# Cross-engine ordering for reuse of the residual and FFN buffers in the hand-synchronised attention and FFN pipeline

A Trainium2 kernel in raw Bass, reviewed for correctness before it was run.

## The reference

~~~python
import numpy as np
import jax
import jax.numpy as jnp
def _softmax(x, axis=-1):
    return jax.nn.softmax(x, axis=axis)
def _gelu(x):
    return jax.nn.gelu(x, approximate=True)
def _silu(x):
    return jax.nn.silu(x)
def _sigmoid(x):
    return jax.nn.sigmoid(x)
def _layernorm(x, axis=-1, eps=1e-05):
    m = jnp.mean(x, axis=axis, keepdims=True)
    v = jnp.var(x, axis=axis, keepdims=True)
    return (x - m) / jnp.sqrt(v + eps)
def _scatter_add(tgt, idx, src, axis=0):
    return tgt.at[idx].add(src)
def _segment_sum(src, seg, n):
    return jax.ops.segment_sum(src, seg, n)
kernel_name = 'mk_xattn_ffn_d1_seqx_r4_ffe084'
def setup_inputs(seed: int=0):
    np.random.seed(seed)
    _w = jnp.asarray
    def _rec_inputs():
        import jax
        import jax.numpy as jnp
        _rk = jax.random.key(seed)
        x = -0.000125 + 0.9999 * jax.random.normal(jax.random.fold_in(_rk, 1), (16, 128, 1024), jnp.float32)
        _lenS = 128 - jax.random.randint(jax.random.fold_in(_rk, 7), (16,), 0, max(1, 128 // 4) + 1, jnp.int32)
        _lenS2 = 128 - jax.random.randint(jax.random.fold_in(_rk, 8), (16,), 0, max(1, 128 // 4) + 1, jnp.int32)
        _ctx_4096P = jax.random.normal(jax.random.fold_in(_rk, 11), (16, 16, 1024), jnp.float32)
        _ctx_4096c = jax.random.dirichlet(jax.random.fold_in(_rk, 511), 0.3 * jnp.ones((16,), jnp.float32), (16, 128))
        _ctx_4096t = jnp.einsum('bsk,bkd->bsd', _ctx_4096c, _ctx_4096P)
        _ctx_4096t = _ctx_4096t * jax.lax.rsqrt(jnp.mean(jnp.square(_ctx_4096t)) + 1e-12) * 0.953939
        ctx_4096 = -1.52775e-05 + 0.999936 * (_ctx_4096t + 0.3 * jax.random.normal(jax.random.fold_in(_rk, 611), (16, 128, 1024), jnp.float32))
        return (x, ctx_4096)
    x, ctx_4096 = _rec_inputs()
    def _L0_xattn_setup():
        import jax, jax.numpy as jnp
        import numpy as np
        H = 8
        C = 2
        def _autocorrelation(Q, K, V):
            B, L, D = Q.shape
            d = D // H
            q = Q.reshape(B, L, H, d).transpose(0, 2, 1, 3)
            k = K.reshape(B, L, H, d).transpose(0, 2, 1, 3)
            v = V.reshape(B, L, H, d).transpose(0, 2, 1, 3)
            qf = jnp.fft.fft(q, axis=2)
            kf = jnp.fft.fft(k, axis=2)
            corr = jnp.fft.ifft(qf * jnp.conj(kf), axis=2).real
            topk = int(C * np.log(L))
            w, idx = jax.lax.top_k(corr.transpose(0, 1, 3, 2), topk)
            w = jax.nn.softmax(w, axis=-1)
            pos = jnp.arange(L)[:, None]
            out = jnp.zeros_like(v)
            for i in range(topk):
                g = jnp.minimum(idx[:, :, None, :, i] + pos, L - 1)
                out = out + w[:, :, None, :, i] * jnp.take_along_axis(v, g, axis=2)
            return out.transpose(0, 2, 1, 3).reshape(B, L, D)
        key = jax.random.key(seed)
        k1, k2, k3 = jax.random.split(key, 3)
        B, L, D = (16, 128, 1024)
        Q = jax.random.normal(k1, (B, L, D), dtype=jnp.float32)
        K = jax.random.normal(k2, (B, L, D), dtype=jnp.float32)
        V = jax.random.normal(k3, (B, L, D), dtype=jnp.float32)
        return {'Q': Q, 'K': K, 'V': V}
    _L0_xattn_all = _L0_xattn_setup()
    _L0_xattn_in = {k: v for k, v in _L0_xattn_all.items() if k in ()}
    del _L0_xattn_all
    def _L0_ffn_setup():
        import jax, jax.numpy as jnp
        import numpy as np
        ALPHA = 32
        R = 16
        SCALING = ALPHA / R
        key = jax.random.key(seed)
        k1, k2, k3, k4 = jax.random.split(key, 4)
        B_, S, D = (4, 512, 1024)
        H, r, O = (8, R, 1024)
        x = jax.random.normal(k1, (B_, S, D), dtype=jnp.float32)
        A = jax.random.normal(k2, (H, r, D), dtype=jnp.float32) * 0.02
        Bm = jax.random.normal(k3, (H, O, r), dtype=jnp.float32) * 0.02
        Wr = jax.random.normal(k4, (H, D), dtype=jnp.float32) * 0.02
        br = jnp.zeros((H,), dtype=jnp.float32)
        return {'x': x, 'A': A, 'B': Bm, 'Wr': Wr, 'br': br}
    _L0_ffn_all = _L0_ffn_setup()
    _L0_ffn_in = {k: v for k, v in _L0_ffn_all.items() if k in ('A', 'B', 'Wr', 'br')}
    del _L0_ffn_all
    return {'x': x, 'ctx_4096': ctx_4096, 'L0_ffn_A': _L0_ffn_in['A'], 'L0_ffn_B': _L0_ffn_in['B'], 'L0_ffn_Wr': _L0_ffn_in['Wr'], 'L0_ffn_br': _L0_ffn_in['br']}
def reference(x, ctx_4096, L0_ffn_A, L0_ffn_B, L0_ffn_Wr, L0_ffn_br):
    import jax
    import jax.numpy as jnp
    def _L0_xattn_ref(Q, K, V):
        import jax, jax.numpy as jnp
        import numpy as np
        H = 8
        C = 2
        def _autocorrelation(Q, K, V):
            B, L, D = Q.shape
            d = D // H
            q = Q.reshape(B, L, H, d).transpose(0, 2, 1, 3)
            k = K.reshape(B, L, H, d).transpose(0, 2, 1, 3)
            v = V.reshape(B, L, H, d).transpose(0, 2, 1, 3)
            qf = jnp.fft.fft(q, axis=2)
            kf = jnp.fft.fft(k, axis=2)
            corr = jnp.fft.ifft(qf * jnp.conj(kf), axis=2).real
            topk = int(C * np.log(L))
            w, idx = jax.lax.top_k(corr.transpose(0, 1, 3, 2), topk)
            w = jax.nn.softmax(w, axis=-1)
            pos = jnp.arange(L)[:, None]
            out = jnp.zeros_like(v)
            for i in range(topk):
                g = jnp.minimum(idx[:, :, None, :, i] + pos, L - 1)
                out = out + w[:, :, None, :, i] * jnp.take_along_axis(v, g, axis=2)
            return out.transpose(0, 2, 1, 3).reshape(B, L, D)
        return _autocorrelation(Q, K, V)
    def _L0_ffn_ref(x, A, B, Wr, br):
        import jax, jax.numpy as jnp
        import numpy as np
        ALPHA = 32
        R = 16
        SCALING = ALPHA / R
        H = A.shape[0]
        router_logits = jnp.einsum('bsd,hd->bsh', x, Wr) + br
        scores = H * jax.nn.softmax(router_logits, axis=-1)
        low = jnp.einsum('bsd,hrd->bshr', x, A)
        out = jnp.einsum('bshr,hor,bsh->bso', low, B, scores)
        return SCALING * out
    x = x + _L0_xattn_ref(_layernorm(x, axis=-1), ctx_4096, ctx_4096)
    x = x + _L0_ffn_ref(_layernorm(x, axis=-1), L0_ffn_A, L0_ffn_B, L0_ffn_Wr, L0_ffn_br)
    return x
_drawn_inputs = setup_inputs
def setup_inputs(seed=0):
    import zlib
    import numpy as np
    out = dict(_drawn_inputs(seed))
    spreads = {'L0_ffn_br': (0.0, 0.1)}
    factors = {}
    for name, (base, spread) in spreads.items():
        noise = np.random.default_rng([zlib.crc32(name.encode()), seed]).standard_normal(out[name].shape)
        drawn = base * np.exp(spread * noise) if base else spread * noise
        out[name] = jnp.asarray(drawn.astype(out[name].dtype))
    for name, factor in factors.items():
        out[name] = (out[name] * factor).astype(out[name].dtype)
    return out
~~~

## The kernel before

This version failed with a data race:

~~~text
RaceCondition: Single-core race (core 0)
WRITE(x20) without proper synchronization with prior op READ(x20) which is Pool instruction #55, but this WRITE is only synchronized with Pool instructions through #54.
Prior Instruction I-1639 :  PL TensorTensor out=[dt.float32@X_set:R[Pool_tmp_1644][[16384, 128], [1, 512]]] in=[dt.float32@ffn_set:[[1024, 128], [1, 512]], dt.float32@x20_set:[[1024, 128], [1, 512]]] op=AluOpType.add  update:S[g_out]++1
Current Instruction I-2227 : DVE TensorTensor out=[dt.float32@x20_set:[[1024, 128], [1, 512]]] in=[dt.float32@pO_set:[[512, 128], [1, 512]], dt.float32@X_set:R[DVE_tmp_2232][[16384, 128], [1, 512]]] op=AluOpType.add  update:S[v_x2]++1
~~~

~~~python
from contextlib import ExitStack
import numpy as np
import concourse.bass as bass
from concourse import mybir
from concourse.alu_op_type import AluOpType as ALU
FP32 = mybir.dt.float32
FP32R = mybir.dt.float32r
ACT = mybir.ActivationFunctionType
AX = mybir.AxisListType
NSEQ, L, D = 16, 128, 1024
GW = 512
NT = GW // 128
NG = NSEQ * D // GW
HEADS, RANK = 8, 16
HR = HEADS * RANK
LOWN = HR + HEADS
DC = D // 128
GAIN = float(HEADS) * 32.0 / RANK
TOPK = int(2 * np.log(L))
EPS = 1e-5
NEG = -3.0e38
SLOTS = 4
FIRST = 5
LOOPS = 6
SETS = ["F", "G", "Gv", "C1", "C2", "D1", "D2", "D3", "D4", "I"]
def dft_matrices():
    n = np.arange(L)
    even = np.outer(np.arange(1, 64), n) * (2 * np.pi / L)
    odd = np.outer(2 * np.arange(64) + 1, n) * (np.pi / L)
    alt = (-1.0) ** n
    F = np.concatenate([np.ones((1, L)), np.cos(even), alt[None], -np.sin(even)])
    G = np.concatenate([np.cos(odd), -np.sin(odd)])
    Gv = G.copy()
    Gv[:, L - 1] -= G.sum(1)
    C1 = np.concatenate([np.ones((1, L)), 2 * np.cos(even), alt[None], 2 * np.cos(even)]) / L
    zero = np.zeros((1, L))
    C2 = np.concatenate([zero, 2 * np.sin(even), zero, -2 * np.sin(even)]) / L
    D1 = C1 / 2
    D2 = -C2 / 2
    D2[0] = 0.5
    D3 = np.concatenate([np.cos(odd), np.cos(odd)]) / L
    D4 = np.concatenate([-np.sin(odd), np.sin(odd)]) / L
    mats = dict(F=F.T, G=G.T, Gv=Gv.T, C1=C1, C2=C2, D1=D1, D2=D2, D3=D3, D4=D4, I=np.eye(L))
    return np.ascontiguousarray(np.concatenate([mats[k] for k in SETS], 1).astype(np.float32))
def build(nc, x, ctx, A, B, Wr, br, mats, out):
    es = ExitStack()
    with es:
        def sb(name, shape, dtype=FP32):
            return es.enter_context(nc.sbuf_tensor(name, shape, dtype))
        def ps(name, shape):
            return es.enter_context(nc.psum_tensor(name, shape, FP32))
        def sem(name):
            return es.enter_context(nc.semaphore(name))
        M_sb = sb("M_sb", [128, len(SETS) * L])
        M = {k: M_sb[:, i * L:(i + 1) * L] for i, k in enumerate(SETS)}
        SPLIT = ["F", "G", "Gv"]
        Mhl = [sb(f"M{p}", [128, len(SPLIT) * L], FP32R) for p in ("hi", "lo")]
        MS = {k: [m[:, i * L:(i + 1) * L] for m in Mhl] for i, k in enumerate(SPLIT)}
        X = sb("X", [128, NSEQ * D])
        CTX = [sb(f"CTX{i}", [128, D]) for i in range(2)]
        Chl = [[sb(f"C{p}{i}", [128, GW], FP32R) for p in ("hi", "lo")] for i in range(2)]
        q = [sb(f"q{i}", [128, GW]) for i in range(2)]
        K = [sb(f"K{i}", [128, GW]) for i in range(SLOTS)]
        Ks = [sb(f"Ks{i}", [128, GW]) for i in range(SLOTS)]
        V = [sb(f"V{i}", [128, GW]) for i in range(SLOTS)]
        Vs = [sb(f"Vs{i}", [128, GW]) for i in range(SLOTS)]
        QK = [sb(f"QK{i}", [128, 2, GW]) for i in range(2)]
        top8 = sb("top8", [128, NT, 8])
        ninth = sb("ninth", [128, NT, 8])
        left1 = sb("left1", [128, NT, L])
        left2 = [sb(f"left2{i}", [128, NT, L]) for i in range(2)]
        E = [sb(f"E{i}", [128, NT, L]) for i in range(2)]
        dtop = sb("dtop", [128, NT, TOPK])
        etop = sb("etop", [128, NT, TOPK])
        stop = sb("stop", [128, NT])
        lnsum = sb("lnsum", [128, NT])
        shift = [sb(f"shift{i}", [128, NT]) for i in range(2)]
        WT = [sb(f"WT{i}", [128, GW]) for i in range(2)]
        WThl = [[sb(f"WT{p}{i}", [128, GW], FP32R) for p in ("hi", "lo")] for i in range(2)]
        PW = [sb(f"PW{i}", [128, 4, GW]) for i in range(2)]
        x2 = [sb(f"x2{i}", [128, D]) for i in range(2)]
        xT = [sb(f"xT{i}", [128, GW]) for i in range(2)]
        ABT = sb("ABT", [128, DC, LOWN])
        BT = sb("BT", [128, D])
        BThl = [sb(f"BT{p}", [128, D], FP32R) for p in ("hi", "lo")]
        pw = [p[:, :, :].rearrange("p (a b) c -> p a (b c)", a=2) for p in PW]
        A_sb, W_sb = pw[0][:, 0, :], pw[0][0:HEADS, 1, :]
        B_sb = pw[1][:, 0, :].rearrange("p (h c r) -> p h c r", h=HEADS, r=RANK)
        B_by = pw[1][:, 1, :].rearrange("p (c h r) -> p c h r", h=HEADS, r=RANK)
        br_sb = sb("br_sb", [128, HEADS])
        amean = sb("amean", [128, 2])
        consts = sb("consts", [128, 3])
        ast = sb("ast", [128, 2, 6])
        st1 = sb("st1", [128, 2, 6])
        mv1 = [sb(f"mv1{i}", [128, 2]) for i in range(2)]
        nm1 = sb("nm1", [128, 2])
        rs1 = [sb(f"rs1{i}", [128, 2]) for i in range(2)]
        st2 = sb("st2", [128, 2, 6])
        mv2 = sb("mv2", [128, 2])
        ve2 = sb("ve2", [128, 1])
        rs2 = sb("rs2", [128, 1])
        lraw = sb("lraw", [128, HEADS])
        lg = sb("lg", [128, HEADS])
        lmax = sb("lmax", [128, 1])
        le = sb("le", [128, HEADS])
        lsum = sb("lsum", [128, 1])
        lrec = sb("lrec", [128, 1])
        sc = sb("sc", [128, HEADS])
        z = sb("z", [128, HEADS, RANK])
        ffn = sb("ffn", [128, D])
        zThl = [sb(f"zT{p}", [128, 128], FP32R) for p in ("hi", "lo")]
        pKV = ps("pKV", [128, GW])
        pQ = ps("pQ", [128, GW])
        pC = ps("pC", [128, NT, L])
        pT = ps("pT", [128, GW])
        pWc = ps("pWc", [128, GW])
        pWn = ps("pWn", [128, GW])
        pO = ps("pO", [128, GW])
        pL = ps("pL", [128, GW])
        pLow, pZ = pL[:, 0:LOWN], pL[:, 256:384]
        d_mat, d_w = sem("d_mat"), sem("d_w")
        d_x = [sem(f"d_x{i}") for i in range(2)]
        d_ctx = [sem(f"d_ctx{i}") for i in range(2)]
        d_ks = [sem(f"d_ks{i}") for i in range(SLOTS)]
        d_vs = [sem(f"d_vs{i}") for i in range(SLOTS)]
        d_out = sem("d_out")
        t_setup, t_K, t_Q, t_V, t_C, t_WT, t_Wc, t_Wn, t_O, t_XT, t_low, t_zT, t_F = (
            sem("t_" + n) for n in "setup K Q V C WT Wc Wn O XT low zT F".split())
        a_setup, a_q, a_K, a_V, a_etop, a_ln, a_E, a_left, a_F, a_WT, a_WThi, a_Chi, a_XT, a_le, a_zT = (
            sem("a_" + n) for n in "setup q K V etop ln E left F WT WThi Chi XT le zT".split())
        v_setup, v_stat, v_stats, v_QK, v_top, v_left1, v_nine, v_left2, v_dtop, v_stop, v_shift0, v_shift = (
            sem("v_" + n) for n in "setup stat stats QK top left1 nine left2 dtop stop shift0 shift".split())
        v_PW, v_x2, v_st, v_mv2, v_lraw, v_lmax, v_lg, v_lrec, v_sc, v_z, v_zTlo, v_BT, v_M, v_prep, v_init, v_apart = (
            sem("v_" + n) for n in "PW x2 st mv2 lraw lmax lg lrec sc z zTlo BT M prep init apart".split())
        g_B, g_Clo, g_WTlo, g_out, g_setup, g_rsa, g_rs1, g_W, g_rsb, g_rs2 = (sem("g_" + n) for n in "B Clo WTlo out setup rsa rs1 W rsb rs2".split())
        block = es.enter_context(nc.Block())
        class At:
            def __init__(self, j, off):
                self.j, self.off = j, off
                self.half = off % 2
                self.r2, self.r4 = off % 2, off % 4
                self.seq_r2 = off // 2 % 2
            def __sub__(self, lag):
                return At(self.j, self.off - lag)
            def exists(self):
                return not isinstance(self.j, int) or 0 <= SLOTS * self.j + self.off < NG
            def count(self, each=1, more=0):
                return self.j * (SLOTS * each) + ((self.off + 1) * each + more)
            def seqs(self, each=1, more=0):
                return self.j * (SLOTS // 2 * each) + ((self.off // 2 + 1) * each + more)
            def turns(self, each):
                return self.j * each + (self.off // SLOTS + 1) * each
            def seq(self):
                return self.j * (SLOTS // 2) + self.off // 2
            def col(self, half=0):
                return self.j * (SLOTS // 2 * D) + (self.off // 2 * D + half * GW)
        def wait(eng, semaphore, value):
            if not isinstance(value, int) or value > 0:
                eng.wait_ge(semaphore, value)
        def wait_apart(eng, semaphore, value):
            wait(eng, semaphore, value)
            if not isinstance(value, int):
                eng.sem_inc(v_apart, 1)
        def split_product(bank, left, right):
            (lh, ll), (rh, rl) = left, right
            nc.tensor.matmul(bank, lh, rh, start=True, stop=False)
            nc.tensor.matmul(bank, lh, rl, start=False, stop=False)
            return nc.tensor.matmul(bank, ll, rh, start=False, stop=True)
        def slots(eng, one_slot, setup={}):
            for s in range(-1, FIRST):
                if s in setup:
                    setup[s]()
                one_slot(At(0, s))
            with eng.Fori(0, LOOPS) as j:
                for k in range(SLOTS):
                    one_slot(At(j, FIRST + k))
            for s in range(FIRST, NG + 5 - SLOTS * LOOPS):
                one_slot(At(LOOPS, s))
        cols = [slice(h * GW, (h + 1) * GW) for h in range(2)]
        tiles = [slice(t * 128, (t + 1) * 128) for t in range(NT)]
        @block.sync
        def _(sp):
            sp.dma_start(X[:, 0:D], x[0]).then_inc(d_x[0], 16)
            sp.dma_start(M_sb[:, :], mats).then_inc(d_mat, 16)
            sp.dma_start(CTX[0][:, :], ctx[0]).then_inc(d_ctx[0], 16)
            sp.dma_start(X[:, D:2 * D], x[1]).then_inc(d_x[1], 16)
            sp.dma_start(CTX[1][:, :], ctx[1]).then_inc(d_ctx[1], 16)
            sp.dma_start(A_sb, A.rearrange("h r d -> (h r) d")).then_inc(d_w, 16)
            sp.dma_start(W_sb, Wr).then_inc(d_w, 16)
            sp.dma_start(br_sb[:, :], br.partition_broadcast(128)).then_inc(d_w, 16)
            sp.dma_start(B_sb.rearrange("p h c r -> p h (c r)"),
                         B.rearrange("h (p c) r -> p h (c r)", p=128)).then_inc(d_w, 16)
            def slot(s):
                if s.exists():
                    r = s.r4
                    wait(sp, a_K, s.count())
                    sp.dma_start(Ks[r][1:64, :], K[r][65:128, :]).then_inc(d_ks[r], 16)
                    sp.dma_start(Ks[r][64:128, :], K[r][0:64, :]).then_inc(d_ks[r], 16)
                    sp.dma_start(Ks[r][0:1, :], CTX[s.seq_r2][127:128, cols[s.half]]).then_inc(d_ks[r], 16)
                    wait(sp, a_V, s.count())
                    sp.dma_start(Vs[r][0:64, :], V[r][64:128, :]).then_inc(d_vs[r], 16)
                    sp.dma_start(Vs[r][64:128, :], V[r][0:64, :]).then_inc(d_vs[r], 16)
                nxt = s - (-4)
                if s.half == 1 and s.exists() and nxt.exists():
                    r = s.seq_r2
                    sp.dma_start(X[:, bass.ds(nxt.col(), D)],
                                 x[bass.ds(nxt.seq(), 1)].rearrange("a p d -> (a p) d")).then_inc(d_x[r], 16)
                    for g in (s - 1, s):
                        wait(sp, d_ks[g.r4], g.turns(48))
                    sp.dma_start(CTX[r][:, :],
                                 ctx[bass.ds(nxt.seq(), 1)].rearrange("a p d -> (a p) d")).then_inc(d_ctx[r], 16)
                f = s - 5
                if f.half == 1 and f.exists():
                    wait(sp, g_out, f.seqs(2))
                    sp.dma_start(out[bass.ds(f.seq(), 1)].rearrange("a p d -> (a p) d"),
                                 X[:, bass.ds(f.col(), D)]).then_inc(d_out, 16)
            slots(sp, slot)
            sp.wait_ge(d_out, 16 * NSEQ)
        @block.tensor
        def _(pe):
            mm = nc.tensor.matmul
            def weights():
                pe.wait_ge(v_setup, 1)
                for u in range(DC // 2):
                    bank = (pT, pO)[u % 2]
                    wait(pe, a_setup, u - 1)
                    for c in (2 * u, 2 * u + 1):
                        at, to = slice(c * 128, (c + 1) * 128), c % 2 * LOWN
                        nc.tensor.transpose(bank[:, to:to + HR], A_sb[:, at], M["I"])
                        last = nc.tensor.transpose(bank[:, to + HR:to + LOWN], W_sb[:, at],
                                                   M["I"][0:HEADS, 0:HEADS])
                    last.then_inc(t_setup, 1)
                pe.wait_ge(g_B, 1)
                for u in range(2):
                    bank = (pT, pO)[u]
                    wait(pe, a_setup, DC // 2 + u - 1)
                    for c in range(4):
                        last = nc.tensor.transpose(bank[:, tiles[c]], B_by[:, 4 * u + c, :, :].rearrange("p h r -> p (h r)"),
                                                   M["I"])
                    last.then_inc(t_setup, 1)
                wait(pe, a_setup, DC // 2 + 2)
                pe.wait_ge(v_BT, 2)
            def slot(s):
                c, g, h, e, f = s - 1, s - 2, s - 3, s - 4, s - 5
                if e.exists():
                    wait(pe, v_x2, e.count())
                    for t in range(NT):
                        at = e.half * GW + t * 128
                        last = nc.tensor.transpose(pO[:, tiles[t]], x2[e.seq_r2][:, at:at + 128], M["I"])
                    last.then_inc(t_XT, 1)
                if s.exists():
                    ctx_halves = [m[:, :] for m in Chl[s.r2]]
                    wait(pe, g_Clo, s.count())
                    wait(pe, a_V, s.count(1, -1))
                    split_product(pKV[:, :], MS["F"], ctx_halves).then_inc(t_K, 1)
                if c.exists():
                    wait(pe, v_QK, c.count(2))
                    wait(pe, a_E, c.count(2, -2))
                    for t in range(NT):
                        mm(pC[:, t, :], QK[c.r2][:, 0, tiles[t]], M["C1"], start=True, stop=False)
                        last = mm(pC[:, t, :], QK[c.r2][:, 1, tiles[t]], M["C2"], start=False, stop=True)
                    last.then_inc(t_C, 1)
                if g.exists():
                    wait(pe, g_W, g.count(2))
                    for t in range(NT):
                        last = nc.tensor.transpose(pT[:, tiles[t]], E[g.r2][:, t, :], M["I"])
                    last.then_inc(t_WT, 1)
                if e.exists():
                    wait(pe, a_XT, e.count())
                    if e.half == 0:
                        wait(pe, v_zTlo, e.seqs(1, -1))
                    for t in range(NT):
                        chunk = e.half * NT + t
                        last = mm(pLow, xT[e.r2][:, tiles[t]], ABT[:, chunk, :],
                                  start=(chunk == 0), stop=(chunk == DC - 1))
                    if e.half == 1:
                        last.then_inc(t_low, 1)
                if h.exists():
                    for p, name in enumerate(("D1", "D2", "D3", "D4")):
                        wait(pe, v_PW, h.count(4, p - 3))
                        last = mm(pO[:, :], M[name], PW[h.r2][:, p, :], start=(p == 0), stop=(p == 3))
                    last.then_inc(t_O, 1)
                if f.half == 1 and f.exists():
                    wait(pe, v_zTlo, f.seqs())
                    if h.exists():
                        wait(pe, v_PW, h.count(4))
                    for b, bank in enumerate((pWc, pWn)):
                        split_product(bank[:, :], [m[:, :] for m in zThl], [m[:, cols[b]] for m in BThl])\
                            .then_inc(t_F, 1)
                if s.exists():
                    wait(pe, a_q, s.count())
                    wait(pe, v_QK, s.count(2, -2))
                    mm(pQ[:, :], M["F"], q[s.r2][:, :], start=True, stop=True).then_inc(t_Q, 1)
                    wait(pe, a_K, s.count())
                    split_product(pKV[:, :], MS["Gv"], ctx_halves).then_inc(t_V, 1)
                if g.exists():
                    w_halves = [m[:, :] for m in WThl[g.r2]]
                    wait(pe, g_WTlo, g.count())
                    if f.half == 1 and f.exists():
                        wait(pe, a_F, f.seqs(2, -1))
                    split_product(pWc[:, :], MS["F"], w_halves).then_inc(t_Wc, 1)
                    if f.half == 1 and f.exists():
                        wait(pe, a_F, f.seqs(2))
                    split_product(pWn[:, :], MS["G"], w_halves).then_inc(t_Wn, 1)
                if e.half == 1 and e.exists():
                    wait(pe, v_z, e.seqs())
                    nc.tensor.transpose(pZ, z[:, :, :].rearrange("p h r -> p (h r)"), M["I"]).then_inc(t_zT, 1)
            pe.wait_ge(d_mat, 16)
            pe.wait_ge(v_M, 2)
            slots(pe, slot, {2: weights})
        @block.scalar
        def _(act):
            act.preload_act_table_set("natural_log_exp_and_others")
            def weights():
                for u in range(DC // 2):
                    act.wait_ge(t_setup, u + 1)
                    act.copy(ABT[:, 2 * u:2 * u + 2, :],
                             (pT, pO)[u % 2][:, 0:2 * LOWN].rearrange("p (c n) -> p c n", c=2)).then_inc(a_setup, 1)
                for u in range(2):
                    act.wait_ge(t_setup, DC // 2 + u + 1)
                    act.copy(BT[:, :].rearrange("k (p c) -> k c p", c=DC)[:, 4 * u:4 * u + 4, :],
                             (pT, pO)[u][:, :].rearrange("k (c p) -> k c p", c=4)).then_inc(a_setup, 1)
            def slot(s):
                c, g, e, f, n = s - 1, s - 2, s - 4, s - 5, s - (-1)
                if f.half == 1 and f.exists():
                    wait(act, t_zT, f.seqs())
                    act.copy(zThl[0][:, :], pZ).then_inc(a_zT, 1)
                if e.exists():
                    wait(act, t_XT, e.count())
                    act.copy(xT[e.r2][:, :], pO[:, :]).then_inc(a_XT, 1)
                if s.exists():
                    wait(act, t_K, s.count())
                    act.copy(K[s.r4][:, :], pKV[:, :]).then_inc(a_K, 1)
                if n.exists():
                    if n.half == 0:
                        wait(act, d_ctx[n.seq_r2], n.turns(16))
                    act.copy(Chl[n.r2][0][:, :], CTX[n.seq_r2][:, cols[n.half]]).then_inc(a_Chi, 1)
                if g.exists():
                    wait(act, t_WT, g.count())
                    act.copy(WThl[g.r2][0][:, :], pT[:, :]).then_inc(a_WThi, 1)
                    act.copy(WT[g.r2][:, :], pT[:, :]).then_inc(a_WT, 1)
                if c.exists():
                    wait(act, v_dtop, c.count())
                    act.activation(etop[:, :, :], dtop[:, :, :], ACT.Exp).then_inc(a_etop, 1)
                if e.half == 1 and e.exists():
                    wait(act, v_lg, e.seqs())
                    act.activation(le[:, :], lg[:, :], ACT.Exp, accum_out=lsum[:, :]).then_inc(a_le, 1)
                if c.exists():
                    wait(act, v_stop, c.count())
                    act.activation(lnsum[:, :], stop[:, :], ACT.Ln).then_inc(a_ln, 1)
                for u in range(2):
                    if c.exists():
                        wait(act, v_shift, c.count())
                        for t in (2 * u, 2 * u + 1):
                            last = act.activation(E[c.r2][:, t, :], pC[:, t, :], ACT.Exp,
                                                  bias=shift[c.r2][:, t:t + 1])
                        last.then_inc(a_E, 1)
                        for t in (2 * u, 2 * u + 1):
                            last = act.activation(left2[c.r2][:, t, :], left2[c.r2][:, t, :], ACT.Exp,
                                                  bias=shift[c.r2][:, t:t + 1])
                        last.then_inc(a_left, 1)
                if f.half == 1 and f.exists():
                    for b in range(2):
                        wait(act, t_F, f.seqs(2, b - 1))
                        act.copy(ffn[:, cols[b]], (pWc, pWn)[b][:, :]).then_inc(a_F, 1)
                if s.exists():
                    wait(act, t_V, s.count())
                    act.copy(V[s.r4][:, :], pKV[:, :]).then_inc(a_V, 1)
                if n.exists():
                    wait(act, g_rs1, n.seqs())
                    act.activation(q[n.r2][:, :], X[:, bass.ds(n.col(n.half), GW)], ACT.Identity,
                                   bias=rs1[n.seq_r2][:, 1:2], scale=rs1[n.seq_r2][:, 0:1]).then_inc(a_q, 1)
            slots(act, slot, {2: weights})
        @block.gpsimd
        def _(pool):
            def slot(s):
                c, g, h, f, n = s - 1, s - 2, s - 3, s - 5, s - (-1)
                if n.exists():
                    hi, lo = Chl[n.r2]
                    wait(pool, a_Chi, n.count())
                    pool.tensor_tensor(lo[:, :], CTX[n.seq_r2][:, cols[n.half]], hi[:, :].bitcast(FP32),
                                       ALU.subtract).then_inc(g_Clo, 1)
                if g.exists():
                    hi, lo = WThl[g.r2]
                    wait(pool, a_WT, g.count())
                    pool.tensor_tensor(lo[:, :], WT[g.r2][:, :], hi[:, :].bitcast(FP32),
                                       ALU.subtract).then_inc(g_WTlo, 1)
                if n.half == 0 and n.exists():
                    mv, rs = mv1[n.seq_r2], rs1[n.seq_r2]
                    wait(pool, v_stats, n.seqs())
                    pool.tensor_tensor(nm1[:, 0:1], mv[:, 0:1], consts[:, 1:2], ALU.mult).then_inc(g_rsa, 1)
                    pool.tensor_tensor(nm1[:, 1:2], mv[:, 1:2], consts[:, 2:3], ALU.add).then_inc(g_rsa, 1)
                    wait(pool, g_rsa, n.seqs(3, -1))
                    pool.tensor_tensor(rs[:, 0:1], nm1[:, 1:2], consts[:, 0:1], ALU.pow).then_inc(g_rsa, 1)
                    wait(pool, g_rsa, n.seqs(3))
                    pool.tensor_tensor(rs[:, 1:2], nm1[:, 0:1], rs[:, 0:1], ALU.mult).then_inc(g_rs1, 1)
                if c.exists():
                    for u in range(2):
                        at = slice(2 * u, 2 * u + 2)
                        wait(pool, a_left, c.count(2, u - 1))
                        pool.tensor_tensor(E[c.r2][:, at, :], E[c.r2][:, at, :], left2[c.r2][:, at, :],
                                           ALU.subtract).then_inc(g_W, 1)
                if h.half == 1 and h.exists():
                    wait(pool, v_mv2, h.seqs())
                    pool.tensor_tensor(ve2[:, :], mv2[:, 1:2], consts[:, 2:3], ALU.add).then_inc(g_rsb, 1)
                    wait(pool, g_rsb, h.seqs())
                    pool.tensor_tensor(rs2[:, :], ve2[:, :], consts[:, 0:1], ALU.pow).then_inc(g_rs2, 1)
                if f.half == 1 and f.exists():
                    for b in range(2):
                        wait(pool, a_F, f.seqs(2, b - 1))
                        pool.tensor_tensor(X[:, bass.ds(f.col(b), GW)], ffn[:, cols[b]],
                                           x2[f.seq_r2][:, cols[b]], ALU.add).then_inc(g_out, 1)
            for i, value in enumerate((-0.5, -1.0, EPS)):
                pool.memset(consts[:, i:i + 1], value).then_inc(g_setup, 1)
            pool.wait_ge(g_setup, 3)
            def weights():
                pool.wait_ge(d_w, 64)
                pool.tensor_copy(B_by.rearrange("p c h r -> p h c r"), B_sb).then_inc(g_B, 1)
            slots(pool, slot, {1: weights})
        @block.vector
        def _(dve):
            def weights():
                dve.wait_ge(d_w, 64)
                done = 0
                for rows, m in ((HR, A_sb), (HEADS, W_sb)):
                    dve.bn_stats(ast[0:rows, 0, :], m[:, cols[0]]).then_inc(v_prep, 1)
                    dve.bn_stats(ast[0:rows, 1, :], m[:, cols[1]]).then_inc(v_prep, 1)
                    dve.wait_ge(v_prep, done + 2)
                    dve.bn_aggr(amean[0:rows, :], ast[0:rows, :, :]).then_inc(v_prep, 1)
                    dve.wait_ge(v_prep, done + 3)
                    dve.tensor_scalar(m[:, :], m[:, :], amean[0:rows, 0:1], None, ALU.subtract).then_inc(v_prep, 1)
                    done += 4
                    dve.wait_ge(v_prep, done)
                dve.memset(lmax[:, :], 0.0).then_inc(v_setup, 1)
            def split_matrices():
                dve.wait_ge(d_mat, 16)
                n = len(SPLIT) * L
                dve.tensor_copy(Mhl[0][:, :], M_sb[:, 0:n]).then_inc(v_M, 1)
                dve.wait_ge(v_M, 1)
                dve.tensor_tensor(Mhl[1][:, :], M_sb[:, 0:n], Mhl[0][:, :].bitcast(FP32), ALU.subtract)\
                    .then_inc(v_M, 1)
            def split_B():
                dve.wait_ge(a_setup, DC // 2 + 2)
                dve.tensor_copy(BThl[0][:, :], BT[:, :]).then_inc(v_BT, 1)
                dve.wait_ge(v_BT, 1)
                dve.tensor_tensor(BThl[1][:, :], BT[:, :], BThl[0][:, :].bitcast(FP32), ALU.subtract).then_inc(v_BT, 1)
            def slot(s):
                c, h, e, f, n = s - 1, s - 3, s - 4, s - 5, s - (-1)
                ffn_here = e.half == 1 and e.exists()
                stats_here = n.half == 0 and n.exists()
                if h.exists():
                    r = h.r4
                    wait(dve, t_Wc, h.count())
                    dve.tensor_tensor(PW[h.r2][:, 0, :], pWc[:, :], K[r][:, :], ALU.mult).then_inc(v_PW, 1)
                    dve.tensor_tensor(PW[h.r2][:, 1, :], pWc[:, :], Ks[r][:, :], ALU.mult).then_inc(v_PW, 1)
                    wait(dve, t_Wn, h.count())
                    wait(dve, a_V, h.count())
                    dve.tensor_tensor(PW[h.r2][:, 2, :], pWn[:, :], V[r][:, :], ALU.mult).then_inc(v_PW, 1)
                    wait(dve, d_vs[r], h.turns(32))
                    dve.tensor_tensor(PW[h.r2][:, 3, :], pWn[:, :], Vs[r][:, :], ALU.mult).then_inc(v_PW, 1)
                if f.half == 1 and f.exists():
                    wait(dve, a_zT, f.seqs())
                    dve.tensor_tensor(zThl[1][:, :], pZ, zThl[0][:, :].bitcast(FP32), ALU.subtract).then_inc(v_zTlo, 1)
                if c.exists():
                    wait_apart(dve, t_C, c.count())
                    for t in range(NT):
                        dve.max(top8[:, t, :], pC[:, t, :]).then_inc(v_top, 1)
                    wait_apart(dve, v_top, c.count(NT))
                    for t in range(NT):
                        dve.match_replace(left1[:, t, :], top8[:, t, :], pC[:, t, :], NEG).then_inc(v_left1, 1)
                    wait(dve, v_left1, c.count(NT))
                    dve.reduce_max(ninth[:, :, 0:1], left1[:, :, :], AX.X).then_inc(v_nine, 1)
                    wait_apart(dve, v_nine, c.count())
                    dve.tensor_tensor(dtop[:, :, 0:8], top8[:, :, :], top8[:, :, 0:1].broadcast_to([128, NT, 8]),
                                      ALU.subtract)
                    dve.tensor_tensor(dtop[:, :, 8:9], ninth[:, :, 0:1], top8[:, :, 0:1],
                                      ALU.subtract).then_inc(v_dtop, 1)
                    for t in range(NT):
                        dve.match_replace(left2[c.r2][:, t, :], ninth[:, t, :], left1[:, t, :], NEG)\
                           .then_inc(v_left2, 1)
                    wait(dve, a_etop, c.count())
                    dve.reduce_sum(stop[:, :], etop[:, :, :], AX.X).then_inc(v_stop, 1)
                if stats_here:
                    wait(dve, d_x[n.seq_r2], n.turns(16))
                    for b in range(2):
                        dve.bn_stats(st1[:, b, :], X[:, bass.ds(n.col(b), GW)]).then_inc(v_stat, 1)
                if ffn_here:
                    wait(dve, t_low, e.seqs())
                    wait(dve, g_rs2, e.seqs())
                    dve.scalar_tensor_tensor(lraw[:, :], pLow[:, HR:LOWN], rs2[:, :], br_sb[:, :],
                                             ALU.mult, ALU.add).then_inc(v_lraw, 1)
                if ffn_here:
                    wait(dve, v_lraw, e.seqs())
                    dve.reduce_max(lmax[:, :], lraw[:, :], AX.X).then_inc(v_lmax, 1)
                    wait(dve, v_lmax, e.seqs())
                    dve.tensor_scalar(lg[:, :], lraw[:, :], lmax[:, :], None, ALU.subtract).then_inc(v_lg, 1)
                if c.exists():
                    wait(dve, a_ln, c.count())
                    dve.scalar_tensor_tensor(shift[c.r2][:, :], top8[:, :, 0], -1.0, lnsum[:, :],
                                             ALU.mult, ALU.subtract).then_inc(v_shift, 1)
                if stats_here:
                    wait_apart(dve, v_stat, n.seqs(2))
                    dve.bn_aggr(mv1[n.seq_r2][:, :], st1[:, :, :]).then_inc(v_stats, 1)
                if ffn_here:
                    wait(dve, a_le, e.seqs())
                    dve.reciprocal(lrec[:, :], lsum[:, :]).then_inc(v_lrec, 1)
                    wait(dve, v_lrec, e.seqs())
                    dve.tensor_scalar(sc[:, :], le[:, :], lrec[:, :], GAIN, ALU.mult, ALU.mult).then_inc(v_sc, 1)
                    wait(dve, v_sc, e.seqs())
                    dve.scalar_tensor_tensor(z[:, :, :], pLow[:, 0:HR].rearrange("p (h r) -> p h r", h=HEADS), rs2[:, :],
                                             sc[:, :].rearrange("p (h a) -> p h a", a=1).broadcast_to([128, HEADS, RANK]),
                                             ALU.mult, ALU.mult).then_inc(v_z, 1)
                if h.exists():
                    mine = x2[h.seq_r2][:, cols[h.half]]
                    wait(dve, t_O, h.count())
                    dve.tensor_tensor(mine, pO[:, :], X[:, bass.ds(h.col(h.half), GW)], ALU.add).then_inc(v_x2, 1)
                    wait(dve, v_x2, h.count())
                    dve.bn_stats(st2[:, h.half, :], mine).then_inc(v_st, 1)
                if s.exists():
                    wait(dve, t_Q, s.count())
                    wait(dve, a_K, s.count())
                    dve.tensor_tensor(QK[s.r2][:, 0, :], pQ[:, :], K[s.r4][:, :], ALU.mult).then_inc(v_QK, 1)
                    wait(dve, d_ks[s.r4], s.turns(48))
                    dve.tensor_tensor(QK[s.r2][:, 1, :], pQ[:, :], Ks[s.r4][:, :], ALU.mult).then_inc(v_QK, 1)
                if h.half == 1 and h.exists():
                    wait_apart(dve, v_st, h.count())
                    dve.bn_aggr(mv2[:, :], st2[:, :, :]).then_inc(v_mv2, 1)
            dve.memset(ninth[:, :, :], NEG).then_inc(v_init, 1)
            dve.wait_ge(v_init, 1)
            slots(dve, slot, {0: split_matrices, 1: weights, 2: split_B})
_INS = ["x", "ctx_4096", "L0_ffn_A", "L0_ffn_B", "L0_ffn_Wr", "L0_ffn_br"]
def kernel(**inputs):
    import concourse.bacc as bacc
    from concourse.bass_utils import run_bass_kernel_spmd
    nc = bacc.Bacc("TRN2", target_bir_lowering=False, num_devices=1)
    arrays = {f"in_{n}": np.ascontiguousarray(inputs[n]) for n in _INS}
    arrays["in_mats"] = dft_matrices()
    args = [nc.dram_tensor(n, a.shape, mybir.dt.from_np(a.dtype), kind="ExternalInput").ap()
            for n, a in arrays.items()]
    out = nc.dram_tensor("out_0", (NSEQ, L, D), FP32, kind="ExternalOutput").ap()
    build(nc, *args, out)
    r = run_bass_kernel_spmd(nc, [arrays], core_ids=[0])
    return r.results[0]["out_0"]
~~~

## The change

The kernel runs 32 half-sequence groups through a software pipeline over five engines, with every dependency carried by a counted semaphore. The residual stream after attention lives in two `x2` buffers chosen by sequence parity, and the Pool engine reads them when it adds the FFN result. The change makes the Vector engine wait on `g_out` before it starts refilling an `x2` buffer, so that the Pool additions from two sequences earlier are complete. The wait is taken once per sequence, at its first half, and covers both halves.

~~~diff
--- before.py
+++ after.py
@@ -511,8 +511,10 @@
                                              sc[:, :].rearrange("p (h a) -> p h a", a=1).broadcast_to([128, HEADS, RANK]),
                                              ALU.mult, ALU.mult).then_inc(v_z, 1)
                 if h.exists():
                     mine = x2[h.seq_r2][:, cols[h.half]]
+                    if h.half == 0:
+                        wait(dve, g_out, h.seqs(2, -4))
                     wait(dve, t_O, h.count())
                     dve.tensor_tensor(mine, pO[:, :], X[:, bass.ds(h.col(h.half), GW)], ALU.add).then_inc(v_x2, 1)
                     wait(dve, v_x2, h.count())
                     dve.bn_stats(st2[:, h.half, :], mine).then_inc(v_st, 1)
~~~

## The check

The check is the build for the chip, then a run in the instruction-level simulator with its race detector on. The run must end, and the outputs must be finite and agree with the reference within bounds. The ways it can end:

A. it passes
B. a data race: two accesses to the same memory (SBUF, PSUM or DRAM) that nothing orders, a PSUM bank conflict among them
C. a semaphore race: a wait that different increments can meet, or an increment or clear that is not ordered with a wait and can change what the wait sees
D. deadlock or hang: instructions wait on each other for ever, whether the build finds the cycle, the simulator stops, or the run times out
E. NaN or inf turns up in an output or on the way
F. wrong values: finite, but they differ from the reference by more than the check allows
G. a read of memory that was never written or still holds another tile's data, or an access out of bounds
H. the build refuses the kernel: no space, an operand or instruction that the hardware rules do not allow, or a check of the builder such as low-precision accumulation
I. the chip stops the program with an error

## The review, before the run

**The new wait.** `h.seqs(2, -4)` is 2(seq+1) − 4 = 2(seq−1). Pool increments `g_out` twice per sequence, so this value means that sequence seq−2, the previous owner of `x2[seq_r2]`, has had both adds done. The second half follows in Vector program order. In the prologue the value is −2 and is skipped. At s=5, j=0 it is a register value of 0 and is met at once. At s=7 it is 2, which closes the reported race. The count is exact.

**Deadlock.** Vector in slot 2·seq+3 waits for Pool adds in slot 2·seq+2. Those need `a_F`, then `t_F`, then `v_zTlo` and `v_PW` of the same slot, plus `v_mv2` from the end of Vector slot 2·seq+2. All come earlier in Vector order, so there is no cycle.

**Checked and safe.**
- `pO`: the XT transposes wait for `v_x2`. The D1 to D4 product waits for `a_XT`.
- `pL`: a new `pLow` group waits for `v_zTlo`, and the `pZ` transpose waits for `v_z`. No other start falls between chunk 0 and chunk 7 of `pLow`.
- `zThl`: Scalar already waited for `t_F` of the previous sequence before it rewrites the tile.
- `mv2` and `rs2`: ordered by `g_rs2` and `v_mv2`.
- `pWc`, `pWn`: ordered by `a_F`, `v_PW`, and at the tail by `a_XT`.
- `X` columns are used once each. The output DMA waits for `g_out`.
- `CTX`, `K`, `Ks`, `V`, `Vs`: reuse first occurs before the old failure point, and the ordering edges persist while the groups exist.
- The numerics are untouched, and the build sees only another wait of an existing form.

**`ffn`, the least trusted place.** There is one buffer. Scalar writes it with `act.copy(ffn[:, cols[b]], ...)` after waiting only for `t_F`. Pool reads it in the final add. The next Scalar write must come after the Pool read two slots earlier, and Scalar never waits on `g_out`. It relies on indirect edges, which have to be followed to the end of the pipeline.

- Steady state: Scalar's `wait(act, g_rs1, n.seqs())` in slot s−1 reaches a Pool instruction of slot s−1, later than the adds of slot s−2. For example, the write in slot 8 is covered by `g_rs1` from Pool slot 7. This holds while n = s+1 exists, through the write in slot 30.
- Slot 32 (f=27): Pool read in slot 30. PE waits for `g_W` from Pool slot 31, then Scalar waits for `t_WT`. Covered.
- Slot 34 (f=29): Pool read in slot 32. PE's slot 33 wait on `g_WTlo` reaches Pool slot 33. The new Vector wait at h=30 (`g_out` ≥ 28) also reaches Scalar through `v_x2` and `t_XT`. Covered.
- Slot 36 (f=31): Pool read in slot 34 (f=29), giving `g_out` 29 and 30. Groups n, c and g no longer exist in Pool slot 34. Its instructions are the `rs2` pair for h=31, then the two adds. Pool slot 35 issues nothing.

For slot 36 the remaining chain is Scalar on `t_zT`, `t_F`, `t_XT` and `v_lg`, PE on `v_x2`, `v_z`, `v_zTlo` and `a_XT`, and Vector on `t_low`, `a_le`, `a_zT` and `g_rs2`. The only Pool semaphore in it is `g_rs2` ≥ 16. Pool sends that before the adds of slot 34, because the `h.half == 1` block precedes the `f.half == 1` block.

The new wait does not help here, since its last instance is h=30 with value 28. Nobody but SP waits for `g_out` ≥ 30. SP's only later semaphore is `d_out`, which only SP reads.

So Scalar's write of `ffn[:, 0:512]` for sequence 15 is not ordered after Pool's read of the same columns for sequence 14. In time the read will almost certainly be long finished. The earlier report was about ordering rather than timing: it called the write synchronised only through the Pool instruction just before the read. The same shape appears here, with the `rs2` power as the last synchronised instruction. The old run stopped around slot 7, so this tail had never been examined.

Chances: A 9%, B 84%, C 2%, D 2%, E 0.5%, F 1%, G 0.5%, H 0.5%, I 0.5%.

Forecast: B.

## The result

The version failed with a data race.

~~~text
RaceCondition: Single-core race (core 0)
WRITE(ffn) without proper synchronization with prior op READ(ffn) which is Pool instruction #262, but this WRITE is only synchronized with Pool instructions through #261.
Prior Instruction I-1783 :  PL TensorTensor wait:S[a_F]>=29 out=[dt.float32@X_set+14336:[[16384, 128], [1, 512]]] in=[dt.float32@ffn_set:[[1024, 128], [1, 512]], dt.float32@x20_set:[[1024, 128], [1, 512]]] op=AluOpType.add  update:S[g_out]++1
Current Instruction I-1502 : ACT TensorCopy wait:S[t_F]>=31 out=[dt.float32@ffn_set:[[1024, 128], [1, 512]]] in=[dt.float32@pWc_set:[[512, 128], [1, 512]]]  update:S[a_F]++1
~~~

## The repair

A later version passed the same check. Against the failing version:

~~~diff
--- before.py
+++ after.py
@@ -342,9 +342,6 @@
                 if c.exists():
                     wait(act, v_dtop, c.count())
                     act.activation(etop[:, :, :], dtop[:, :, :], ACT.Exp).then_inc(a_etop, 1)
-                if e.half == 1 and e.exists():
-                    wait(act, v_lg, e.seqs())
-                    act.activation(le[:, :], lg[:, :], ACT.Exp, accum_out=lsum[:, :]).then_inc(a_le, 1)
                 if c.exists():
                     wait(act, v_stop, c.count())
                     act.activation(lnsum[:, :], stop[:, :], ACT.Ln).then_inc(a_ln, 1)
@@ -359,7 +356,12 @@
                             last = act.activation(left2[c.r2][:, t, :], left2[c.r2][:, t, :], ACT.Exp,
                                                   bias=shift[c.r2][:, t:t + 1])
                         last.then_inc(a_left, 1)
+                    if u == 0 and e.half == 1 and e.exists():
+                        wait(act, v_lg, e.seqs())
+                        act.activation(le[:, :], lg[:, :], ACT.Exp, accum_out=lsum[:, :]).then_inc(a_le, 1)
                 if f.half == 1 and f.exists():
+                    if not c.exists():
+                        wait(act, g_out, f.seqs(2, -2))
                     for b in range(2):
                         wait(act, t_F, f.seqs(2, b - 1))
                         act.copy(ffn[:, cols[b]], (pWc, pWn)[b][:, :]).then_inc(a_F, 1)
@@ -480,27 +482,35 @@
                            .then_inc(v_left2, 1)
                     wait(dve, a_etop, c.count())
                     dve.reduce_sum(stop[:, :], etop[:, :, :], AX.X).then_inc(v_stop, 1)
-                if stats_here:
-                    wait(dve, d_x[n.seq_r2], n.turns(16))
-                    for b in range(2):
-                        dve.bn_stats(st1[:, b, :], X[:, bass.ds(n.col(b), GW)]).then_inc(v_stat, 1)
                 if ffn_here:
                     wait(dve, t_low, e.seqs())
                     wait(dve, g_rs2, e.seqs())
                     dve.scalar_tensor_tensor(lraw[:, :], pLow[:, HR:LOWN], rs2[:, :], br_sb[:, :],
                                              ALU.mult, ALU.add).then_inc(v_lraw, 1)
+                if c.exists():
+                    wait(dve, a_ln, c.count())
+                    dve.scalar_tensor_tensor(shift[c.r2][:, :], top8[:, :, 0], -1.0, lnsum[:, :],
+                                             ALU.mult, ALU.subtract).then_inc(v_shift, 1)
                 if ffn_here:
                     wait(dve, v_lraw, e.seqs())
                     dve.reduce_max(lmax[:, :], lraw[:, :], AX.X).then_inc(v_lmax, 1)
                     wait(dve, v_lmax, e.seqs())
                     dve.tensor_scalar(lg[:, :], lraw[:, :], lmax[:, :], None, ALU.subtract).then_inc(v_lg, 1)
-                if c.exists():
-                    wait(dve, a_ln, c.count())
-                    dve.scalar_tensor_tensor(shift[c.r2][:, :], top8[:, :, 0], -1.0, lnsum[:, :],
-                                             ALU.mult, ALU.subtract).then_inc(v_shift, 1)
+                if stats_here:
+                    wait(dve, d_x[n.seq_r2], n.turns(16))
+                    for b in range(2):
+                        dve.bn_stats(st1[:, b, :], X[:, bass.ds(n.col(b), GW)]).then_inc(v_stat, 1)
                 if stats_here:
                     wait_apart(dve, v_stat, n.seqs(2))
                     dve.bn_aggr(mv1[n.seq_r2][:, :], st1[:, :, :]).then_inc(v_stats, 1)
+                if h.exists():
+                    mine = x2[h.seq_r2][:, cols[h.half]]
+                    if h.half == 0:
+                        wait(dve, g_out, h.seqs(2, -4))
+                    wait(dve, t_O, h.count())
+                    dve.tensor_tensor(mine, pO[:, :], X[:, bass.ds(h.col(h.half), GW)], ALU.add).then_inc(v_x2, 1)
+                    wait(dve, v_x2, h.count())
+                    dve.bn_stats(st2[:, h.half, :], mine).then_inc(v_st, 1)
                 if ffn_here:
                     wait(dve, a_le, e.seqs())
                     dve.reciprocal(lrec[:, :], lsum[:, :]).then_inc(v_lrec, 1)
@@ -510,14 +520,6 @@
                     dve.scalar_tensor_tensor(z[:, :, :], pLow[:, 0:HR].rearrange("p (h r) -> p h r", h=HEADS), rs2[:, :],
                                              sc[:, :].rearrange("p (h a) -> p h a", a=1).broadcast_to([128, HEADS, RANK]),
                                              ALU.mult, ALU.mult).then_inc(v_z, 1)
-                if h.exists():
-                    mine = x2[h.seq_r2][:, cols[h.half]]
-                    if h.half == 0:
-                        wait(dve, g_out, h.seqs(2, -4))
-                    wait(dve, t_O, h.count())
-                    dve.tensor_tensor(mine, pO[:, :], X[:, bass.ds(h.col(h.half), GW)], ALU.add).then_inc(v_x2, 1)
-                    wait(dve, v_x2, h.count())
-                    dve.bn_stats(st2[:, h.half, :], mine).then_inc(v_st, 1)
                 if s.exists():
                     wait(dve, t_Q, s.count())
                     wait(dve, a_K, s.count())
~~~

## Which parts matter

Each of these was run through the same check:

- the repair without its part at lines 504 to 520 (from `if ffn_here:`) of the failing version: passed the check
- only the part of the repair at lines 345 to 347 (from `if e.half == 1 and e.exists():`) of the failing version: deadlocked ("DeadlockException: Deadlock detected! / simulate(): machine quiescent with 12 timeline(s) still parked — deadlock: /   core 0 I-1239: parked on SemWait { wait: SyncWait { sync_type: semaphore, id: 126, ant_name: Some("t_zT"), wait_mode: sem_ge_reg, wait_value: None, wait_reg: Some("Activation_tmp_1236") }, receive_overhead_ns: 8 }")
- only the part of the repair at lines 362 to 363 (from `if f.half == 1 and f.exists():`) of the failing version: failed with a data race ("RaceCondition: Single-core race (core 0) / READ(lsum) without proper synchronization with prior op WRITE(lsum) which is Activation instruction #88, but this READ is only synchronized with Activation instructions through #83. / Prior Instruction I-1222 : ACT Activation wait:S[v_lg]>=R[Activation_tmp_1210] out=[dt.float32@le_set:[[8, 128], [1, 8]], dt.float32@lsum_set:[[1, 128], [1, 1]]] in=[dt.float32@lg_set:[[8, 128], [1, 8]], 0, 1, 0] func=ActivationFunctionType.Exp  update:S[a_le]++1")
- only the part of the repair at lines 483 to 486 (from `if stats_here:`) of the failing version: deadlocked ("DeadlockException: Deadlock detected! / simulate(): machine quiescent with 32 timeline(s) still parked — deadlock: /   core 0 I-1061: parked on SemWait { wait: SyncWait { sync_type: semaphore, id: 177, ant_name: Some("g_rs1"), wait_mode: sem_ge_imm, wait_value: Some(1), wait_reg: None }, receive_overhead_ns: 8 }")
- only the part of the repair at lines 492 to 492 (from `if ffn_here:`) of the failing version: failed with a data race ("RaceCondition: Single-core race (core 0) / WRITE(shift0) without proper synchronization with prior op WRITE(shift0) which is DVE instruction #36, but this WRITE is only synchronized with DVE instructions through #33. / Prior Instruction I-1849 : DVE TensorScalarPtr wait:S[a_ln]>=1 out=[dt.float32@shift0_set:[[4, 128], [1, 4]]] in=[dt.float32@top8_set:[[32, 128], [8, 4]], -1, dt.float32@lnsum_set:[[4, 128], [1, 4]]] op0=AluOpType.mult reverse0=False op1=AluOpType.subtract reverse1=False apply_transpose=False is_tensor_scalar_addr=False is_scalar_tensor_te")
- only the part of the repair at lines 497 to 500 (from `if c.exists():`) of the failing version: failed with a data race ("RaceCondition: Single-core race (core 0) / WRITE(st1) without proper synchronization with prior op WRITE(st1) which is DVE instruction #2, but this WRITE is only synchronized with DVE instructions through #1. / Prior Instruction I-1795 : DVE BNStats wait:S[d_x0]>=16 out=[dt.float32@st1_set:[[12, 128], [1, 6]]] in=[dt.float32@X_set:[[16384, 128], [1, 512]]]  update:S[v_stat]++1")

## Why

**The fault.** `ffn` is one buffer. Scalar refills it with `act.copy(ffn[:, cols[b]], (pWc, pWn)[b][:, :])` after waiting only for `t_F`. Pool reads it in the final add and then raises `g_out`. In the failing version Scalar never waits on `g_out`, so each refill depends on indirect edges to be ordered after Pool's previous read.

**Placing the message.** The Pool read waits `a_F>=29`, which is `f.seqs(2, b - 1)` with b = 0 and sequence 14. Its output offset 14336 is 14 × 1024. The Scalar write waits `t_F>=31`, which is the same form for sequence 15. The groups are f = 29 and f = 31, so the read is in Pool slot 34 and the write in Scalar slot 36.

**Why nothing orders them.** Before slot 34, groups n, c and g supply later Pool signals: `g_rs1`, `g_W` and `g_WTlo`. By slot 34 none of those groups exists. Pool slot 34 issues the `ve2`/`rs2` pair for h = 31, then the two adds for sequence 14. Pool slot 35 issues nothing.

The last Pool signal that reaches Scalar is therefore `g_rs2` >= 16, through Vector's FFN work for sequence 15. It is raised one instruction before the first add.

The tool's numbers agree. Counting Pool's engine instructions in the code puts that add at 257 and the `rs2` power at 256, against #262 and #261. The earlier report shows the same offset of five, with the first add of sequence 0 at 50 by count and #55 in the message. What the five are is not shown.

The wait added by the change stops at h = 30 with value 28, so it cannot cover sequence 14. The earlier `x20` race is no longer what the tool reports.

**The line that removes it.** `if not c.exists(): wait(act, g_out, f.seqs(2, -2))` applies in slots 34 and 36, with values 28 and 30. In slot 36 the value 30 means that both adds of sequence 14 are complete before Scalar writes. That is a real ordering edge, so it cures the fault. It closes no cycle: those adds wait for `a_F` 29 and 30, which Scalar raises in slot 34, and the pair ahead of them waits for `v_mv2` 16, which Vector raises in slot 34 and which needs nothing that Scalar does after slot 34.

**The rest of the repair.** The run without lines 504 to 520 passed, so moving the `x2` block is unnecessary.

Each of the other parts holds one half of a move, or halves of two, and their lone runs fail for that reason:
- Lines 345 to 347 alone delete the `le` activation, so nothing raises `a_le`. Vector stops at `wait(dve, a_le, e.seqs())` before it makes `z`. PE's `pZ` transpose, later in the chain, waits for `v_z`. Scalar then parks on `t_zT`.
- Lines 362 to 363 alone keep the old `le` activation and add a second. `a_le` then rises twice per sequence, and Vector's read of `lsum` is released too early.
- Lines 483 to 486 alone delete the `bn_stats` pair. `v_stat` never rises, so Pool never raises `g_rs1`, on which Scalar parks.
- Line 492 alone issues the `shift` write twice. Lines 497 to 500 alone issue the `bn_stats` pair twice and delete the `shift` write.

By the code, these moves cannot affect the tail race. The `shift` and `bn_stats` blocks need c or n, which do not exist from slot 33 on. The last `le` activation, in slot 35, keeps its place in Scalar order.

**Not settled.** No run has the `g_out` wait by itself, because the part that carries it also carries the second `le` activation. By the code, that two-line wait alone would remove this race (not run). The lone runs stopped on earlier failures and say nothing about `ffn`.

## On a chip

It would do harm only if Pool's adds for sequence 14 had not finished reading `ffn` when Scalar's copies for sequence 15 overwrote it; the output of sequence 14 could then take wrong FFN values. The Trainium skill (Trainium Architecture — The Big Picture) calls unsynchronised access to the same memory by independent engines a real hazard, but nothing shown measures the gap between the two here, and a long chain of other work lies between `g_rs2` 16, raised just before the first add, and the copy.

## The review in hindsight

The review was right and named the exact pair of accesses. The deciding step was to follow the pipeline past the loop instead of stopping at the steady state: "Groups n, c and g no longer exist in Pool slot 34." It then asked which Pool signal still reaches Scalar, and used the order of two Pool blocks to settle it: "the `h.half == 1` block precedes the `f.half == 1` block."

That predicted a write synchronised only through the `rs2` power, which the message's #261 against #262 bears out. It also checked that the new wait's last instance, 28 at h = 30, falls short of sequence 14. No step in it is contradicted by the runs.

## What to carry to other kernels

When a buffer's reuse is ordered only by indirect semaphore edges, check it again in the drain of the pipeline, where the stages that supplied those edges no longer run. For each reuse of a buffer that a compute instruction reads, find the last signal on a compute instruction of the reader's engine that reaches the writer, and see whether it is raised before or after the read in that engine's code order. After one race is closed, examine the part of the program that the earlier run never reached. When a repair moves a block that raises a semaphore, apply both halves together: the lone halves here deadlocked or raced.
